# Two attention layers with modulation and residuals, pipelined over eight batches

A Trainium2 kernel in raw Bass, and a series of changes to it. Each change is traced through the code, then its result is given.

The kernel runs eight batches through a software pipeline whose `step(r, l, b, f, n)` holds five batches at five stages, and each step is divided into 16 slots. Four engines each run their own copy of the slot loop: the tensor engine does products and transposes into PSUM, the scalar and vector engines move results out, and the gpsimd engine prepares operands in SBUF. The sync engine issues the DMAs of each step without a slot loop. The working PSUM banks `ps_a`, `ps_b` and `ps_c` are handed from user to user by `use`, which waits for the recorded reader of the bank's previous content and records the next one. All other order between engines comes from counting semaphores, whose per-batch targets `at(batch, per_batch, more)` computes. An engine takes its slots in program order, so a wait holds back everything that engine has after it.

## The inputs

The reference program's inputs, by name, type and shape:

~~~text
x: float32 [8, 256, 512]
cond_2048: float32 [8, 512]
L0_cond_W_emb: float32 [512, 1024]
L0_cond_b_emb: float32 [1024]
L0_cond_g_norm: float32 [512]
L0_cond_W_qkv: float32 [512, 1536]
L0_cond_g_q: float32 [32]
L0_cond_g_k: float32 [32]
L0_cond_W_out: float32 [512, 512]
L1_cond_Wq: float32 [16, 256, 16]
L1_cond_Wk: float32 [16, 256, 16]
L1_cond_Wv: float32 [16, 256, 16]
L1_cond_Wo: float32 [256, 256]
~~~

## The kernel

This version passes the check below. Parts that the changes do not touch are left out, as marked.

~~~python
import concourse.bass as bass
from concourse import mybir
from contextlib import ExitStack
B, N, D, H, HD = 8, 256, 512, 16, 32
P = 128
NT = N // P
KC = D // P
G = 4
NG = H // G
NP = H // 2
S1, DK = 512, 16
ET, QT = N // P, S1 // P
SHIFT_ROW = 3 * HD
PAIR = 7 * HD
ODD = 3 * HD
EPS = 1e-6
NEG = 1e30
QKV_SLOTS = {0: 0, 1: 1, 2: 2, 3: 3, 4: 4, 5: 5}
STACK_SLOTS = {6: (0, 1), 7: (2, 3), 8: (4, 5), 9: (6, 7), 12: (8, 9), 13: (10, 11)}
STACK3_SLOTS = {0: (12, 13), 1: (14, 15)}
MAX_SLOTS = {8: (0, 1), 9: (2, 3), 10: (None, 4), 11: (5, 6), 12: (7,), 14: (8, 9), 15: (10, 11)}
MAX3_SLOTS = {2: (None, 12), 3: (13,), 4: (14,), 5: (15,)}
MAX_T_SLOTS = {6: 1, 14: 0}
XT_SLOTS = {10: 0, 11: 1}
WOUT_SLOTS = {6: 0, 7: 1}
PROJ1_SLOTS = {8: 0, 9: 1}
SCORE1_SLOTS = {10: 0, 11: 1, 12: 2, 13: 3}
E1T_SLOTS = {12: 0, 13: 1, 14: 2, 15: 3}
PV1_SLOTS = {13: 0, 14: 1, 15: 2}
NORM_SLOTS = {2: 0, 3: 1, 4: 2, 5: 3}
HI_SLOTS = {3: 0, 4: 1, 5: 2, 6: 3}
O_SPLIT_SLOTS = {8: 0, 9: 1, 13: 2}
PLACE_SLOT = 14
F32 = mybir.dt.float32
F32R = mybir.dt.float32r
ACT = mybir.ActivationFunctionType
ALU = mybir.AluOpType
AX = mybir.AxisListType
def at(batch, per_batch, more):
    return batch * per_batch + more
def wait(eng, sem, value):
    if not isinstance(value, int) or value > 0:
        eng.wait_ge(sem, value)
def maxima_of(slot, k, batch, slots):
    heads = slots.get(slot, ())[k:k + 1] if batch is not None else ()
    return [h for h in heads if h is not None]
def settle(eng, count, batch):
    if not isinstance(batch, int):
        eng.sem_inc(count, 1)
def f32(ap):
    return ap.bitcast(F32)
def build(nc, x, cond, W_emb, b_emb, g_norm, W_qkv, g_q, g_k, W_out, L1_Wq, L1_Wk, L1_Wv, L1_Wo, out):
    ctx = ExitStack()
    with ctx:
        def sb(name, shape, dt=F32, where=ctx):
            return where.enter_context(nc.sbuf_tensor(name, shape, dt))
        def sem(name):
            return ctx.enter_context(nc.semaphore(name))
# ... lines 59 to 124 left out
        def bank(name):
            return ctx.enter_context(nc.psum_tensor(name, [P, 512], F32))
        ps_logit = [bank(f"ps_logit{k}") for k in range(2)]
        ps_max = [bank(f"ps_max{k}") for k in range(2)]
        ps_o = bank("ps_o")
        ps_a, ps_b, ps_c = bank("ps_a"), bank("ps_b"), bank("ps_c")
        s_cond, s_rows, s_wout, s_wo1, s_w1, s_gains = map(
            sem, ["s_cond", "s_rows", "s_wout", "s_wo1", "s_w1", "s_gains"])
        s_wemb = [sem(f"s_wemb{k}") for k in range(KC)]
        s_wqkv = [sem(f"s_wqkv{k}") for k in range(KC)]
        s_x, s_resid, s_mask, s_out = map(sem, ["s_x", "s_resid", "s_mask", "s_out"])
        s_shift = [sem(f"s_shift{k}") for k in range(2)]
        s_const, s_ident, s_condT, s_condT_sb, s_mod_ps, s_mod_b, s_mod, s_wsplit, s_w1sb, s_wo1sb, s_gain = map(
            sem, ["s_const", "s_ident", "s_condT", "s_condT_sb", "s_mod_ps", "s_mod_b", "s_mod", "s_wsplit",
                  "s_w1sb", "s_wo1sb", "s_gain"])
        s_mod_rows, s_modT = sem("s_mod_rows"), sem("s_modT")
        s_whi, s_ones, s_ones1, s_wdiag = sem("s_whi"), sem("s_ones"), sem("s_ones1"), sem("s_wdiag")
        p_xT, p_qkv, p_stack, p_max, p_maxT, p_logit, p_o, p_wout = map(
            sem, ["p_xT", "p_qkv", "p_stack", "p_max", "p_maxT", "p_logit", "p_o", "p_wout"])
        p_proj1, p_vT, p_score1, p_eT, p_o1, p_out1 = map(
# ... lines 145 to 162 left out
        def steps(eng, step):
            step(None, None, None, None, 0)
            step(None, None, None, 0, 1)
            step(None, None, 0, 1, 2)
            step(None, 0, 1, 2, 3)
            with eng.Fori(2, B - 2) as i:
                step(i - 2, i - 1, i, i + 1, i + 2)
            step(B - 4, B - 3, B - 2, B - 1, None)
            step(B - 3, B - 2, B - 1, None, None)
            step(B - 2, B - 1, None, None, None)
            step(B - 1, None, None, None, None)
        @block.sync
        def _(sp):
            sp.dma_start(cond_in[:], cond).then_inc(s_cond, 16)
            sp.dma_start(rows_in[0:8, :], b_emb.rearrange("(c p) -> c p", p=P)).then_inc(s_rows, 16)
            sp.dma_start(rows_in[8:12, :], g_norm.rearrange("(c p) -> c p", p=P)).then_inc(s_rows, 16)
            w_emb_v = W_emb.rearrange("(c p) n -> p c n", p=P)
            def load_x(n):
                if not isinstance(n, int) or n > 0:
                    sp.wait_ge(p_xT, at(n, 2, 0))
                settle(sp, passed_sp, n)
                sp.dma_start(x_in[:], x[n].rearrange("(t p) d -> p t d", p=P)).then_inc(s_x, 16)
            def load_weights():
                for c in range(KC):
                    sp.dma_start(w_emb_in[:, c], w_emb_v[:, c]).then_inc(s_wemb[c], 16)
                w_qkv_v = W_qkv.rearrange("(c p) n -> p c n", p=P)
                for c in range(KC):
                    sp.dma_start(w_qkv_in[:, c], w_qkv_v[:, c]).then_inc(s_wqkv[c], 16)
                sp.dma_start(gq_bc[:], g_q.partition_broadcast(P)).then_inc(s_gains, 16)
                sp.dma_start(gk_bc[:], g_k.partition_broadcast(P)).then_inc(s_gains, 16)
                sp.dma_start(w_out_in[:], W_out.rearrange("(c p) n -> p c n", p=P)).then_inc(s_wout, 16)
                for k in range(2):
                    sp.dma_start(wo1_in[k * DK:(k + 1) * DK],
                                 L1_Wo.rearrange("(j i) n -> i j n", i=DK)).then_inc(s_wo1, 16)
                for k, w in enumerate((L1_Wq, L1_Wk, L1_Wv)):
                    sp.dma_start(w1_in[:, k], w[1].rearrange("(e p) d -> p e d", p=P)).then_inc(s_w1, 16)
            def shift_rows(half, batch):
                wait(sp, v_shift, at(batch, 2, half + 1))
                settle(sp, passed_sp, batch)
                h0 = half * (H // 2)
                wait(sp, p_logit, at(batch, H, -(H // 2)) if half == 0 else at(batch, H, 0))
                settle(sp, passed_sp, batch)
                for t in range(NT):
                    sp.dma_start(
                        f32(q_stack[SHIFT_ROW:SHIFT_ROW + 1, h0:h0 + H // 2, t * P:(t + 1) * P]),
                        f32(shift_T[half][t * (H // 2):(t + 1) * (H // 2), :]),
                    ).then_inc(s_shift[half], 16)
            def step(r, l, b, f, n):
                if n is not None:
                    load_x(n)
                    if isinstance(n, int) and n == 0:
                        load_weights()
                if l is not None and isinstance(l, int) and l == 0:
                    sp.wait_ge(s_wsplit, KC + 1)
                    sp.wait_ge(s_wo1sb, 1)
                    sp.wait_ge(s_w1sb, 7)
                if l is not None:
                    wait(sp, v_head1, at(l, 12, 0))
                    settle(sp, passed_sp, l)
                    wait(sp, v_k1, at(l, 1, 0))
                    settle(sp, passed_sp, l)
                    wait(sp, g_pad, at(l, 1, 0))
                    settle(sp, passed_sp, l)
                    sp.dma_start(mask_bc[:], cond[l].partition_broadcast(P)).then_inc(s_mask, 16)
                if r is not None:
                    sp.wait_ge(v_x2, at(r, 2, 2))
                    settle(sp, passed_sp, r)
                    sp.dma_start(out[r].rearrange("(t p) d -> p t d", p=P), x1[:]).then_inc(s_out, 16)
                if l is not None:
                    wait(sp, s_out, at(l, 16, 0))
                    settle(sp, passed_sp, l)
                    sp.dma_start(x1[:], x[l].rearrange("(t p) d -> p t d", p=P)).then_inc(s_resid, 16)
                if b is not None:
                    shift_rows(1, b)
                if f is not None:
                    shift_rows(0, f)
            steps(sp, step)
            sp.wait_ge(s_out, 16 * B)
        @block.gpsimd
        def _(pool):
# ... lines 243 to 253 left out
            def copy(dst, src):
                return g.tensor_scalar(dst, src, 1.0, 0.0, ALU.mult, ALU.add)
            def gains():
                pool.wait_ge(s_gains, 32)
                g.tensor_tensor(gain_bc[:], gq_bc[:], gk_bc[:], ALU.mult).then_inc(s_gain, 1)
                pool.wait_ge(s_gain, 1)
                g.tensor_scalar(gain_bc[:], gain_bc[:], HD ** -0.5, 0.0, ALU.mult, ALU.add).then_inc(s_gain, 1)
                pool.wait_ge(s_gain, 2)
            def stack_ones():
                pool.wait_ge(s_mod_ps, 2 * KC)
                pool.wait_ge(s_wsplit, KC)
                g.memset(f32(k_stack[SHIFT_ROW:SHIFT_ROW + 1, :, :]), 1.0).then_inc(s_ones, 1)
                pool.wait_ge(s_ones, 1)
            def out_diagonal():
                pool.wait_ge(s_wout, 16)
                for c in range(KC):
                    block_c = w_out_in[:, c, c * P:(c + 1) * P]
                    g.tensor_tensor(block_c, block_c, ident, ALU.add).then_inc(s_wdiag, 1)
            def layer1_weights():
                pool.wait_ge(s_w1, 48)
                for k in range(3):
                    g.tensor_copy(wq1[:, :, 32 * k:32 * k + DK], w1_in[:, 0]).then_inc(s_w1sb, 1)
                    g.tensor_copy(wk1[:, :, 32 * k:32 * k + DK], w1_in[:, 1]).then_inc(s_w1sb, 1)
                g.tensor_copy(wq1[:, :, 96:96 + DK], w1_in[:, 2]).then_inc(s_w1sb, 1)
            def modulation(n):
                wait(pool, a_xnT, at(n, 4, 0))
                settle(pool, passed_pool, n)
                pool.wait_ge(s_mod, 2)
                g.tensor_copy(mod_cur[:], mod_all[:, n]).then_inc(g_mod, 1)
            def x_normalise(n):
                pool.wait_ge(a_xy, at(n, 1, 1))
                settle(pool, passed_pool, n)
                g.tensor_tensor(x_t[:], x_y[:], x_y[:], ALU.mult).then_inc(g_xn, 1)
                g.tensor_scalar(x_ms[:], x_ms[:], 1.0, EPS, ALU.mult, ALU.add).then_inc(g_xn, 1)
                pool.wait_ge(g_xn, at(n, 5, 2))
                g.tensor_tensor(x_t[:], x_ms[:], x_t[:], ALU.mult).then_inc(g_xn, 1)
                pool.wait_ge(g_xn, at(n, 5, 3))
                settle(pool, passed_pool, n)
                g.tensor_scalar(x_t[:], x_t[:], -0.5, 1.5, ALU.mult, ALU.add).then_inc(g_xn, 1)
                pool.wait_ge(g_xn, at(n, 5, 4))
                g.tensor_tensor(x_y[:], x_y[:], x_t[:], ALU.mult).then_inc(g_xn, 1)
                pool.wait_ge(g_xn, at(n, 5, 5))
                settle(pool, passed_pool, n)
                for t in range(NT):
                    g.tensor_scalar(x_in[:, t], x_in[:, t], x_y[:, t:t + 1], 0.0, ALU.mult, ALU.add).then_inc(g_x, 1)
            def x_split(n):
                pool.wait_ge(a_xnT, at(n, 4, 4))
# ... lines 301 to 318 left out
            def k_gain(f, t):
                pool.wait_ge(a_sq, at(f, 4, 2 * t + 2))
                k = qk_raw[:, t, 1].rearrange("p (h d) -> p h d", d=HD)
                gain = gain_bc[:].unsqueeze(1).to_broadcast([P, H, HD])
                g.tensor_tensor(k, k, gain, ALU.mult).then_inc(g_kgain, 1)
# ... lines 324 to 332 left out
            def o_lo_part(b, grp):
                pool.wait_ge(a_ohi, at(b, NG, grp + 1))
                g.tensor_tensor(o_lo[:, grp], o_n[grp % 2][:], f32(o_hi[:, grp]), ALU.subtract).then_inc(g_olo, 1)
# ... lines 336 to 351 left out
            def step(r, l, b, f, n):
                if f is not None and isinstance(f, int) and f == 0:
                    gains()
                    stack_ones()
                if n is not None and isinstance(n, int) and n == 0:
                    x_normalise(n)
                    modulation(n)
                for s in range(H):
                    if b is not None and s == 0:
                        v_place(b, 1)
                    if l is not None and s == 1:
                        o_lo_part(l, NG - 1)
                    if f is not None and s in (1, 3):
                        k_gain(f, s // 2)
                    if f is not None and s in HI_SLOTS:
                        split(f, HI_SLOTS[s])
                    if l is not None and s == 4:
                        mask_bias(l)
                    if l is not None and s == 9:
                        k1_split(l)
                    if b is not None and s in O_SPLIT_SLOTS:
                        o_lo_part(b, O_SPLIT_SLOTS[s])
                    if n is not None and s == 8 and not (isinstance(n, int) and n == 0):
                        x_normalise(n)
                        modulation(n)
                    if n is not None and s == 12:
                        x_split(n)
                    if f is not None and s == PLACE_SLOT:
                        v_place(f, 0)
                if f is not None and isinstance(f, int) and f == 0:
                    out_diagonal()
                    layer1_weights()
            steps(pool, step)
        @block.scalar
        def _(act):
# ... lines 387 to 389 left out
            def weights_hi(c):
                act.wait_ge(s_wqkv[c], 16)
                a.activation(wqkv_hi[:, c], w_qkv_in[:, c], ACT.Copy).then_inc(s_whi, 1)
            def wout_hi_part():
                act.wait_ge(s_wdiag, KC)
                a.activation(wout_hi[:], w_out_in[:], ACT.Copy).then_inc(s_whi, 1)
# ... lines 396 to 407 left out
            def modulate(n, j):
                act.wait_ge(g_mod, at(n, 1, 1))
                act.wait_ge(p_xT, at(n, 2, j + 1))
                for c in (2 * j, 2 * j + 1):
                    a.activation(xn_T[:, c], ps_a[:, (c % 2) * N:(c % 2 + 1) * N], ACT.Identity,
                                 scale=mod_cur[:, c:c + 1], bias=mod_cur[:, KC + c:KC + c + 1]).then_inc(a_xnT, 1)
            def qk_out(f, j):
                t, k = j // 2, j % 2
                act.wait_ge(p_qkv, at(f, 6, j + 1))
                wait(act, g_split, at(f, 8, 0))
                a.activation(qk_raw[:, t, k], ps_a[:], ACT.Copy).then_inc(a_raw, 1)
# ... lines 419 to 438 left out
            def v_out(f, t):
                act.wait_ge(p_qkv, at(f, 6, 5 + t))
                wait(act, g_vpad, at(f, 2, 0))
                a.activation(v_raw[:, t], ps_a[:], ACT.Copy).then_inc(a_v, 1)
            def stack_out(f, j, ps):
                grp, k, t = j // 4, j // 2 % 2, j % 2
                dst = (q_stack, k_stack)[k]
                act.wait_ge(p_stack, at(f, 4 * NG, j + 1))
                a.activation(dst[0:SHIFT_ROW, grp * G:(grp + 1) * G, t * P:(t + 1) * P],
                             ps[0:SHIFT_ROW, :].rearrange("p (h n) -> p h n", h=G), ACT.Copy).then_inc(a_stack, 1)
            def exp(b, h):
                act.wait_ge(p_logit, at(b, H, h + 1))
                wait(act, p_o, at(b, H, h - 1))
                a.activation(e[h % 2][:].rearrange("p t n -> p (t n)"), ps_logit[h % 2][:],
                             ACT.Exp).then_inc(a_e, 1)
# ... lines 454 to 457 left out
                o = o_n[grp % 2][k * 2 * HD:(k + 1) * 2 * HD, :]
                a.activation(o, ps_o[2 * HD:4 * HD, 0:N], ACT.Ln).then_inc(a_oln, 1)
                act.wait_ge(a_oln, at(b, NP, pair + 1))
                a.activation(o, o, ACT.Exp, scale=-1.0).then_inc(a_oy, 1)
            def o_hi_part(b, grp):
                act.wait_ge(v_o, at(b, NP, 2 * grp + 2))
                wait(act, p_wout, at(b, 2, 0))
                a.activation(o_hi[:, grp], o_n[grp % 2][:], ACT.Copy).then_inc(a_ohi, 1)
            def q1_out(l):
                act.wait_ge(p_proj1, at(l, 2, 1))
                wait(act, p_score1, at(l, 4, 0))
                a.activation(q1, ps_c[0:96, :], ACT.Copy, scale=-(DK ** -0.5)).then_inc(a_q1, 1)
                wait(act, p_vT, at(l, 1, 0))
                a.activation(kv1[96:112], ps_c[96:112, :], ACT.Copy).then_inc(a_vT, 1)
            def v1_hi(l):
                act.wait_ge(p_vT, at(l, 1, 1))
                wait(act, p_o1, at(l, 4, 0))
                a.activation(v1[:, :, 0:DK], ps_b[:, 0:QT * DK].rearrange("p (t d) -> p t d", d=DK),
                             ACT.Copy).then_inc(a_v1, 1)
            def exp1(l, q):
                act.wait_ge(v_score1, at(l, 4, q + 1))
                a.activation(e1[q % 2][:], e1[q % 2][:], ACT.Exp, scale=-1.0,
                             bias=min1[:, q:q + 1]).then_inc(a_e1, 1)
            def e1_hi_out(l, q):
                act.wait_ge(p_eT, at(l, 4, q + 1))
                wait(act, p_o1, at(l, 4, q))
                a.activation(e1_hi[:].rearrange("p t n -> p (t n)"), ps_b[:], ACT.Copy).then_inc(a_e1hi, 1)
            def sums1_out(l, q):
                act.wait_ge(p_o1, at(l, 4, q + 1))
                if q == 0:
                    act.wait_ge(g_k1lo, at(l, 1, 1))
                a.activation(sums1[:, q * P:(q + 1) * P], ps_c[0:4 * DK, 0:P], ACT.Copy).then_inc(a_sums, 1)
            def step(r, l, b, f, n):
                if n is not None and isinstance(n, int) and n == 0:
                    x_squares(n, 0)
                    x_squares(n, 1)
                    x_rsqrt(n)
                    weights_hi(0)
                    weights_hi(1)
                if f is not None and isinstance(f, int) and f == 0:
                    act.wait_ge(s_gain, 2)
                for s in range(H):
                    if b is not None:
                        exp(b, s)
                    if s == 0 and l is not None:
                        o_reciprocal(l, NP - 1)
                    if b is not None and s % 2 == 0 and s >= 2:
                        o_reciprocal(b, s // 2 - 1)
                    if r is not None and s == 0:
                        sums1_out(r, 3)
                    if l is not None and s in PV1_SLOTS:
                        sums1_out(l, PV1_SLOTS[s])
                    if f is not None and QKV_SLOTS.get(s, 9) < 4:
                        qk_out(f, QKV_SLOTS[s])
                    if f is not None and 4 <= QKV_SLOTS.get(s, 9) < 6:
                        v_out(f, QKV_SLOTS[s] - 4)
                    if b is not None and s in STACK3_SLOTS:
                        stack_out(b, STACK3_SLOTS[s][0], ps_b)
                    if f is not None and s in STACK_SLOTS:
                        stack_out(f, STACK_SLOTS[s][0], ps_a)
                    if l is not None:
                        if s == 8:
                            q1_out(l)
                        if s == 10:
                            v1_hi(l)
                        if s in E1T_SLOTS:
                            e1_hi_out(l, E1T_SLOTS[s])
                        if s - 1 in SCORE1_SLOTS:
                            exp1(l, SCORE1_SLOTS[s - 1])
                    if f is not None and s in NORM_SLOTS:
                        qk_rsqrt(f, NORM_SLOTS[s])
                    if f is not None and QKV_SLOTS.get(s, 9) < 4:
                        qk_square(f, QKV_SLOTS[s])
                    if l is not None and s == 1:
                        o_hi_part(l, NG - 1)
                    if f is not None and s in HI_SLOTS:
                        qk_hi(f, HI_SLOTS[s])
                    if b is not None and s in O_SPLIT_SLOTS:
                        o_hi_part(b, O_SPLIT_SLOTS[s])
                    if n is not None and not (isinstance(n, int) and n == 0):
                        if s in (5, 6):
                            x_squares(n, s - 5)
                        if s == 7:
                            x_rsqrt(n)
                    if n is not None and s in XT_SLOTS:
                        modulate(n, XT_SLOTS[s])
                if n is not None and isinstance(n, int) and n == 0:
                    weights_hi(2)
                    weights_hi(3)
                if f is not None and isinstance(f, int) and f == 0:
                    wout_hi_part()
            steps(act, step)
        @block.vector
        def _(dve):
# ... lines 552 to 556 left out
            def all_modulations():
                dve.wait_ge(s_condT_sb, 2)
                dve.wait_ge(s_mod_ps, 2 * KC)
                for half in range(2):
                    v.tensor_copy(mod_rows[:, half * D:(half + 1) * D],
                                  (ps_b, ps_c)[half][0:B, :]).then_inc(s_mod_rows, 1)
                dve.wait_ge(s_modT, 1)
                v.tensor_tensor(mod_all[:].rearrange("p b c -> p c b"),
                                ps_b[:, 0:2 * KC * B].rearrange("p (c b) -> p c b", b=B),
                                biasgain_T[:, 0:8].unsqueeze(2).to_broadcast([P, 8, B]), ALU.add).then_inc(s_mod_b, 1)
                dve.wait_ge(s_mod_b, 1)
                v.tensor_scalar(mod_all[:, :, 0:KC], mod_all[:, :, 0:KC], 1.0, None, ALU.add).then_inc(s_mod, 1)
                dve.wait_ge(s_mod, 1)
                v.tensor_tensor(mod_all[:, :, 0:KC], mod_all[:, :, 0:KC],
                                biasgain_T[:, 8:12].unsqueeze(1).to_broadcast([P, B, KC]), ALU.mult).then_inc(s_mod, 1)
            def weights_lo(c):
                dve.wait_ge(s_whi, c + 1)
                v.tensor_tensor(wqkv_lo[:, c], w_qkv_in[:, c], f32(wqkv_hi[:, c]), ALU.subtract).then_inc(s_wsplit, 1)
            def more_weights():
                dve.wait_ge(s_whi, KC + 1)
                v.tensor_tensor(wout_lo[:], w_out_in[:], f32(wout_hi[:]), ALU.subtract).then_inc(s_wsplit, 1)
                dve.wait_ge(s_wo1, 32)
                v.tensor_reduce(wo1, wo1_in[:].rearrange("i j n -> i n j"), AX.X, ALU.add).then_inc(s_wo1sb, 1)
                dve.wait_ge(s_wsplit, KC + 1)
                dve.wait_ge(s_wo1sb, 1)
                dve.wait_ge(s_w1sb, 7)
                v.memset(f32(v1[:, :, 2 * DK:]), 1.0).then_inc(s_ones1, 1)
            def newton(y, ms, t, count, seen):
                v.tensor_tensor(t, y, y, ALU.mult).then_inc(count, 1)
                dve.wait_ge(count, seen(1))
                v.scalar_tensor_tensor(out=t, in0=ms, scalar=EPS, in1=t, op0=ALU.add, op1=ALU.mult).then_inc(count, 1)
                dve.wait_ge(count, seen(2))
                v.tensor_scalar(t, t, -0.5, 1.5, ALU.mult, ALU.add).then_inc(count, 1)
                dve.wait_ge(count, seen(3))
                return v.tensor_tensor(y, y, t, ALU.mult)
            def mean_squares(f, j):
                dve.wait_ge(a_sq, at(f, 4, j + 1))
                v.tensor_reduce(head_ms[:, j], squares[j % 2].rearrange("p (h d) -> p h d", d=HD),
                                AX.X, ALU.add).then_inc(v_ms, 1)
            def qk_norm(f, j):
                t, k = j // 2, j % 2
# ... lines 598 to 604 left out
                v.tensor_tensor(val, val, head_y[:, j].unsqueeze(2).to_broadcast([P, H, HD]),
                                ALU.mult).then_inc(v_qkn, 1)
            def stack_out(f, j, ps):
                grp, k, t = j // 4, j // 2 % 2, j % 2
                dst = (q_stack, k_stack)[k]
                dve.wait_ge(p_stack, at(f, 4 * NG, j + 1))
                v.tensor_copy(dst[0:SHIFT_ROW, grp * G:(grp + 1) * G, t * P:(t + 1) * P],
                              ps[0:SHIFT_ROW, :].rearrange("p (h n) -> p h n", h=G)).then_inc(v_stack, 1)
            def row_max(b, h):
                dve.wait_ge(p_max, at(b, H, h + 1))
                v.tensor_reduce(maxima[:, h // 8, :, h % 8], ps_max[h % 2][:].rearrange("p (t n) -> p t n", t=NT),
                                AX.X, ALU.max).then_inc(v_max, 1)
            def shift_out(batch, half):
                dve.wait_ge(p_maxT, at(batch, 2, half + 1))
                wait(dve, s_shift[half], at(batch, 32, 0))
                v.tensor_scalar(shift_T[half][:], (ps_a, ps_b)[half][0:H, 0:P], -1.0, None, ALU.mult).then_inc(v_shift, 1)
            def o_norm(b, pair):
                grp, k = pair // 2, pair % 2
                dve.wait_ge(a_oy, at(b, NP, pair + 1))
                o = o_n[grp % 2][k * 2 * HD:(k + 1) * 2 * HD, :]
                sums, dens = ps_o[0:2 * HD, 0:N], ps_o[2 * HD:4 * HD, 0:N]
                v.scalar_tensor_tensor(out=dens, in0=dens, scalar=-1.0, in1=o, op0=ALU.mult,
                                       op1=ALU.mult).then_inc(v_oy, 1)
                v.tensor_tensor(o, sums, o, ALU.mult).then_inc(v_oy, 1)
                dve.wait_ge(v_oy, at(b, 2 * NP, 2 * pair + 2))
                v.scalar_tensor_tensor(out=o, in0=dens, scalar=2.0, in1=o, op0=ALU.add,
                                       op1=ALU.mult).then_inc(v_o, 1)
            def x1_out(l, t):
                dve.wait_ge(p_wout, at(l, 2, t + 1))
                dve.wait_ge(s_resid, at(l, 16, 16))
                v.tensor_tensor(x1[:, t], ps_c[:], x1[:, t], ALU.add).then_inc(v_x1, 1)
            def q1_lo(l):
                dve.wait_ge(a_q1, at(l, 1, 1))
                dve.wait_ge(a_vT, at(l, 1, 1))
                v.scalar_tensor_tensor(out=q1[32:64], in0=ps_c[32:64, :], scalar=-(DK ** -0.5),
                                       in1=f32(q1[32:64]), op0=ALU.mult, op1=ALU.subtract).then_inc(v_q1, 1)
            def k1_mask(l):
                dve.wait_ge(p_proj1, at(l, 2, 2))
                dve.wait_ge(s_mask, at(l, 16, 16))
                wait(dve, v_head1, at(l, 12, 0))
                v.tensor_tensor(kv1[0:96], ps_b[0:96, :], mask_bc[0:96, :], ALU.mult).then_inc(v_k1, 1)
            def v1_lo(l):
                dve.wait_ge(a_v1, at(l, 1, 1))
                v.tensor_tensor(v1[:, :, DK:2 * DK], ps_b[:, 0:QT * DK].rearrange("p (t d) -> p t d", d=DK),
                                f32(v1[:, :, 0:DK]), ALU.subtract).then_inc(v_v1, 1)
            def score1(l, q):
                dve.wait_ge(p_score1, at(l, 4, q + 1))
                dve.wait_ge(g_pad, at(l, 1, 1))
                wait(dve, p_eT, at(l, 4, q - 1) if q >= 2 else at(l, 4, 0))
                settle(dve, passed_dve, l)
                v.tensor_tensor_reduce(out=e1[q % 2][:], in0=ps_c[:], in1=pad_bias[:], scale=1.0, scalar=3e38,
                                       op0=ALU.add, op1=ALU.min, accum_out=min1[:, q:q + 1]).then_inc(v_score1, 1)
            def e1_lo_out(l, q):
                dve.wait_ge(a_e1hi, at(l, 4, q + 1))
                v.tensor_tensor(e1_lo[:].rearrange("p t n -> p (t n)"), ps_b[:],
                                f32(e1_hi[:]).rearrange("p t n -> p (t n)"), ALU.subtract).then_inc(v_e1lo, 1)
            def head1_out(l, q):
                cols = slice(q * P, (q + 1) * P)
                dve.wait_ge(a_sums, at(l, 4, q + 1))
                wait(dve, p_out1, at(l, 2, 0))
                v.reciprocal(head1_T[:, cols], sums1[2 * DK:4 * DK, cols]).then_inc(v_head1, 1)
                dve.wait_ge(v_head1, at(l, 12, 3 * q + 1))
                v.tensor_tensor(head1_T[:, cols], head1_T[:, cols], sums1[0:2 * DK, cols], ALU.mult).then_inc(v_head1, 1)
                dve.wait_ge(v_head1, at(l, 12, 3 * q + 2))
                v.tensor_tensor(head1_T[:, cols], head1_T[:, cols], mask_bc[0:2 * DK, cols],
                                ALU.mult).then_inc(v_head1, 1)
            def x2_out(r, t):
                dve.wait_ge(p_out1, at(r, 2, t + 1))
                v.tensor_tensor(x1[:, t], (ps_b, ps_c)[t][:], x1[:, t], ALU.add).then_inc(v_x2, 1)
            def step(r, l, b, f, n):
                if n is not None and isinstance(n, int) and n == 0:
                    all_modulations()
                    weights_lo(0)
                    weights_lo(1)
                    weights_lo(2)
                    weights_lo(3)
                for s in range(H):
                    for h in maxima_of(s, 0, b, MAX3_SLOTS):
                        row_max(b, h)
                    for h in maxima_of(s, 0, f, MAX_SLOTS):
                        row_max(f, h)
                    if s == 6 and b is not None:
                        shift_out(b, 1)
                    if l is not None and s == 0:
                        o_norm(l, NP - 1)
                    if b is not None and s % 2 == 0 and s >= 2:
                        o_norm(b, s // 2 - 1)
                    if r is not None and s == 2:
                        head1_out(r, 3)
                    if f is not None and s in NORM_SLOTS:
                        qk_norm(f, NORM_SLOTS[s])
                    if f is not None and QKV_SLOTS.get(s, 9) < 4:
                        mean_squares(f, QKV_SLOTS[s])
                    if l is not None and s in WOUT_SLOTS:
                        x1_out(l, WOUT_SLOTS[s])
                    if r is not None and s == 3:
                        x2_out(r, 0)
                        x2_out(r, 1)
                    if l is not None:
                        if s == 9:
                            k1_mask(l)
                        if s == 10:
                            v1_lo(l)
                        if s in E1T_SLOTS:
                            e1_lo_out(l, E1T_SLOTS[s])
                    if s == 14 and f is not None:
                        shift_out(f, 0)
                    for h in maxima_of(s, 1, b, MAX3_SLOTS):
                        row_max(b, h)
                    for h in maxima_of(s, 1, f, MAX_SLOTS):
                        row_max(f, h)
                    if l is not None and s in SCORE1_SLOTS:
                        score1(l, SCORE1_SLOTS[s])
                    if l is not None and s in (14, 15):
                        head1_out(l, s - 14)
                    if b is not None and s in STACK3_SLOTS:
                        stack_out(b, STACK3_SLOTS[s][1], ps_c)
                    if f is not None and s in STACK_SLOTS:
                        stack_out(f, STACK_SLOTS[s][1], ps_b if s < 12 else ps_a)
                    if l is not None and s == 8:
                        q1_lo(l)
                    if r is not None and s == 0:
                        head1_out(r, 2)
                if f is not None and isinstance(f, int) and f == 0:
                    more_weights()
            steps(dve, step)
        @block.tensor
        def _(pe):
            mm, tr = nc.tensor.matmul, nc.tensor.transpose
# ... lines 734 to 739 left out
            def modulation_product():
# ... lines 741 to 747 left out
                for m in range(2 * KC):
                    ins = tr(ps_b[:, m * B:(m + 1) * B], mod_rows[:, m * P:(m + 1) * P], ident[0:B, 0:B])
                ins.then_inc(s_modT, 1)
            def product3(ps, a_hi_, a_lo_, w_hi_, w_lo_, toks, cols, part):
                todo = [(a, w, c) for c in range(KC) for a, w in ((a_hi_, w_hi_), (a_lo_, w_hi_), (a_hi_, w_lo_))]
                half = len(todo) // 2
# ... lines 754 to 757 left out
            freed = {"a": (s_condT_sb, 2), "b": (s_mod_b, 1), "c": (s_mod_rows, 2)}
            def use(name, reader, value):
                if freed[name] is not None:
                    wait(pe, *freed[name])
                freed[name] = (reader, value)
                return {"a": ps_a, "b": ps_b, "c": ps_c}[name]
            def x_T(n, j):
                ps = use("a", a_xnT, at(n, 4, 2 * j + 2))
                pe.wait_ge(g_x, at(n, 2, 2))
                for c in range(2):
                    for t in range(NT):
                        ins = tr(ps[:, c * N + t * P:c * N + (t + 1) * P],
                                 x_in[:, t, (2 * j + c) * P:(2 * j + c + 1) * P], ident)
                ins.then_inc(p_xT, 1)
            def qkv_product(f, j, part):
                t = j // 2 if j < 4 else j - 4
# ... lines 774 to 779 left out
                if part == 1:
                    ins.then_inc(p_qkv, 1)
            def out_product(l, t, part):
                if part == 0:
# ... lines 784 to 786 left out
                if part == 1:
                    ins.then_inc(p_wout, 1)
            def stack(f, j):
                grp, k, t = j // 4, j // 2 % 2, j % 2
# ... lines 791 to 793 left out
                for h in range(G):
                    ins = tr(ps[0:SHIFT_ROW, h * P:(h + 1) * P].bitcast(F32R), qk_split[:, k, t, grp * G + h, :],
                             ident_r[:])
                ins.then_inc(p_stack, 1)
            def max_logits(b, h):
                wait(pe, v_max, at(b, H, h - 1))
                pe.wait_ge(a_stack, at(b, 8, 2 * (h // G + 1)))
                pe.wait_ge(v_stack, at(b, 8, 2 * (h // G + 1)))
                for t in range(NT):
                    ins = mm(ps_max[h % 2][:, t * N:(t + 1) * N], q_stack[0:SHIFT_ROW, h, t * P:(t + 1) * P],
                             k_stack[0:SHIFT_ROW, h, :], start=True, stop=True)
                ins.then_inc(p_max, 1)
            def max_T(batch, half):
                ps = use("ab"[half], v_shift, at(batch, 2, half + 1))
                pe.wait_ge(v_max, at(batch, H, (half + 1) * (H // 2)))
                tr(ps[0:H, 0:P], maxima[:, half].rearrange("p t h -> p (t h)"), ident).then_inc(p_maxT, 1)
            def logits(b, h):
                wait(pe, a_e, at(b, H, h - 1))
                pe.wait_ge(s_shift[h // 8], at(b, 32, 32))
                for t in range(NT):
                    ins = mm(ps_logit[h % 2][:, t * N:(t + 1) * N], k_stack[:, h, t * P:(t + 1) * P],
                             q_stack[:, h, :], start=True, stop=True)
                ins.then_inc(p_logit, 1)
            def weighted_v(b, h):
                pair, odd = h // 2, h % 2
                if odd == 0:
                    wait(pe, v_o, at(b, NP, pair))
                pe.wait_ge(a_e, at(b, H, h + 1))
                pe.wait_ge(g_vpad, at(b, 2, 1 if pair < 6 else 2))
                for t in range(NT):
                    lhsT = v_pad[:, t, pair, odd * ODD:odd * ODD + P]
                    ins = mm(ps_o[:, 0:N], lhsT, e[h % 2][:, t, :],
                             start=(odd == 0 and t == 0), stop=(odd == 1 and t == NT - 1))
                ins.then_inc(p_o, 1)
            def project1(l, k):
                w, m = ((wq1, 112), (wk1, 96))[k]
                ps = use("cb"[k], (v_q1, v_k1)[k], at(l, 1, 1))
                pe.wait_ge(v_x1, at(l, 2, 2))
                for t in range(ET):
                    ins = mm(ps[0:m, :], w[:, t, :], x1[:, t, :], start=(t == 0), stop=(t == ET - 1))
                ins.then_inc(p_proj1, 1)
            def v1_T(l):
                ps = use("b", v_v1, at(l, 1, 1))
                pe.wait_ge(a_vT, at(l, 1, 1))
                settle(pe, passed_pe, l)
                for t in range(QT):
                    ins = tr(ps[:, t * DK:(t + 1) * DK], kv1[96:112, t * P:(t + 1) * P], ident[96:112, 96:112])
                ins.then_inc(p_vT, 1)
            def scores1(l, q):
                ps = use("c", v_score1, at(l, 4, q + 1))
                pe.wait_ge(v_q1, at(l, 1, 1))
                pe.wait_ge(g_k1lo, at(l, 1, 1))
                mm(ps[:], q1[:, q * P:(q + 1) * P], k1, start=True, stop=True).then_inc(p_score1, 1)
            def e1_transposes(l, q):
                ps = use("b", v_e1lo, at(l, 4, q + 1))
                pe.wait_ge(a_e1, at(l, 4, q + 1))
                for t in range(QT):
                    ins = tr(ps[:, t * P:(t + 1) * P], e1[q % 2][:, t * P:(t + 1) * P], ident)
                ins.then_inc(p_eT, 1)
            def weighted_v1(l, q):
                ps = use("c", a_sums, at(l, 4, q + 1))
                pe.wait_ge(v_e1lo, at(l, 4, q + 1))
                pe.wait_ge(v_v1, at(l, 1, 1))
                for t in range(QT):
                    mm(ps[:, 0:P], v1[:, t, :], e1_hi[:, t, :], start=(t == 0), stop=False)
                    ins = mm(ps[:, 0:P], v1[:, t, :], e1_lo[:, t, :], start=False, stop=(t == QT - 1))
                ins.then_inc(p_o1, 1)
            def out1(r, t):
                ps = use("bc"[t], v_x2, at(r, 2, t + 1))
                pe.wait_ge(v_head1, at(r, 12, 12))
                mm(ps[:], wo1[:, t * P:(t + 1) * P], head1_T, start=True, stop=True).then_inc(p_out1, 1)
            def step(r, l, b, f, n):
                if n is not None and isinstance(n, int) and n == 0:
# ... lines 867 to 881 left out
                for s in range(H):
                    def products(part):
                        if f is not None and s in QKV_SLOTS:
                            qkv_product(f, QKV_SLOTS[s], part)
                        if l is not None and s in WOUT_SLOTS:
                            out_product(l, WOUT_SLOTS[s], part)
                    def stacks(k):
                        if b is not None and s in STACK3_SLOTS:
                            stack(b, STACK3_SLOTS[s][k])
                        if f is not None and s in STACK_SLOTS:
                            stack(f, STACK_SLOTS[s][k])
                    def maxima_products(k):
                        for h in maxima_of(s, k, b, MAX3_SLOTS):
                            max_logits(b, h)
                        for h in maxima_of(s, k, f, MAX_SLOTS):
                            max_logits(f, h)
# ... lines 898 to 920 left out
                        e1_transposes(l, E1T_SLOTS[s])
                    if r is not None and s == 3:
                        out1(r, 0)
                        out1(r, 1)
                    maxima_products(1)
                    if l is not None:
                        if s in SCORE1_SLOTS:
                            scores1(l, SCORE1_SLOTS[s])
                    stacks(1)
                    if n is not None and s in XT_SLOTS:
                        x_T(n, XT_SLOTS[s])
            steps(pe, step)
_INS = ['x', 'cond_2048', 'L0_cond_W_emb', 'L0_cond_b_emb', 'L0_cond_g_norm', 'L0_cond_W_qkv', 'L0_cond_g_q',
        'L0_cond_g_k', 'L0_cond_W_out', 'L1_cond_Wq', 'L1_cond_Wk', 'L1_cond_Wv', 'L1_cond_Wo']
_OUT = ((B, N, D), 'float32')
def kernel(**inputs):
    import numpy as _np
    import concourse.bacc as _bacc
    from concourse import mybir as _mybir
# ... lines 940 to 942 left out
    for name in _INS:
        a = _np.ascontiguousarray(inputs[name])
        arrays[f"in_{name}_dram"] = a
        args.append(nc.dram_tensor(f"in_{name}_dram", a.shape, _mybir.dt.from_np(a.dtype), kind="ExternalInput").ap())
    shape, dtype = _OUT
    args.append(nc.dram_tensor("out_0_dram", shape, _mybir.dt.from_np(_np.dtype(dtype)), kind="ExternalOutput").ap())
# ... lines 949 to 952 left out
~~~

## The check

Each version is built for the chip and then run in the instruction-level simulator with its race detector on. The run must end, and the outputs must be finite and agree with the reference within bounds. A version can fail by a data race (a PSUM bank conflict among them), a semaphore race, a deadlock, NaN or inf, wrong values, a read of memory that it has not written, or a refusal by the build. The simulator fills memory that was never written with NaN and refuses most reads of bytes that still belong to an earlier tile.

## Change 1, to the kernel above

~~~diff
--- before.py
+++ after.py
@@ -464,7 +464,7 @@
                 wait(act, p_wout, at(b, 2, 0))
                 a.activation(o_hi[:, grp], o_n[grp % 2][:], ACT.Copy).then_inc(a_ohi, 1)
             def q1_out(l):
-                act.wait_ge(p_proj1, at(l, 2, 1))
+                act.wait_ge(p_proj1, at(l, 2, 2))
                 wait(act, p_score1, at(l, 4, 0))
                 a.activation(q1, ps_c[0:96, :], ACT.Copy, scale=-(DK ** -0.5)).then_inc(a_q1, 1)
                 wait(act, p_vT, at(l, 1, 0))
@@ -516,7 +516,7 @@
                     if f is not None and s in STACK_SLOTS:
                         stack_out(f, STACK_SLOTS[s][0], ps_a)
                     if l is not None:
-                        if s == 8:
+                        if s == 9:
                             q1_out(l)
                         if s == 10:
                             v1_hi(l)
~~~

The change makes q1_out wait for both projections of the batch on p_proj1 instead of the first, and moves it on the scalar engine from slot 8 to slot 9. Two things are to be checked: whether project1(l, 1) can be issued without anything the vector engine does after q1_lo in slot 8, and whether ps_c keeps the query projection until q1_out and q1_lo have read it.

project1(l, 1) belongs to slot 9. It waits for `pe.wait_ge(v_x1, at(l, 2, 2))`, posted by x1_out in slots 6 and 7, and takes bank b. The reader bank b waits for is stack_out(f, 5, ps_b) of slot 8, printed before q1_lo. max_logits of heads 2 and 3 needs v_max 16f + 1 and 16f + 2, posted by row_max of heads 0 and 1 in slot 8. weighted_v up to head 9 needs v_o 8b + 4, posted by o_norm(b, 3) in slot 8. All of these stand before q1_lo, so project1(l, 1) is issued while q1_lo waits. On the scalar engine q1_out now stands behind exp(b, 9), which needs weighted_v up to head 7 and the shift rows that shift_out(b, 1) prepares in slot 6, and behind stack_out(f, 6, ps_a), whose bank was last read by the scalar engine's stack_out(f, 4, ps_a) in slot 8. Neither needs q1_lo, so q1_out then releases it.

project1(l, 0) records v_q1 at l + 1 as the reader of ps_c, and project1(l, 1) writes ps_b. The next write to ps_c is scores1(l, 0) in slot 10, behind `pe.wait_ge(v_q1, at(l, 1, 1))`. q1_lo posts that count, and it starts only after a_q1 and a_vT, the two reads in q1_out. Both readers are finished before ps_c changes.

Verdict: it passes the check.

Result: the version passed the check.

## Change 2, to the kernel above

~~~diff
--- before.py
+++ after.py
@@ -701,7 +701,7 @@
                         x2_out(r, 0)
                         x2_out(r, 1)
                     if l is not None:
-                        if s == 9:
+                        if s == 8:
                             k1_mask(l)
                         if s == 10:
                             v1_lo(l)
@@ -721,7 +721,9 @@
                         stack_out(b, STACK3_SLOTS[s][1], ps_c)
                     if f is not None and s in STACK_SLOTS:
                         stack_out(f, STACK_SLOTS[s][1], ps_b if s < 12 else ps_a)
-                    if l is not None and s == 8:
+                    for h in maxima_of(s, 2, f, MAX_SLOTS):
+                        row_max(f, h)
+                    if l is not None and s == 9:
                         q1_lo(l)
                     if r is not None and s == 0:
                         head1_out(r, 2)
~~~

The change moves k1_mask to slot 8 and q1_lo to slot 9 on the vector engine, and adds a third row_max position to each slot. Two things are to be checked: whether ps_c and q1 stay intact until q1_lo reads them in slot 9, and whether the tensor engine can finish project1(l, 1) without a v_stack or v_max increment that follows k1_mask.

project1(l, 0) fills ps_c in slot 8. The next product there, scores1(l, 0) in slot 10, waits for v_q1 at l + 1, which q1_lo itself posts. q1 is next written by q1_out of the following batch, behind `wait(act, p_score1, at(l, 4, 0))`. Both buffers stay intact through slot 9.

The first step with an l is `step(None, 0, 1, 2, 3)`, so f = 2. In slot 8 the vector engine now meets k1_mask before stack_out(f, 5, ps_b). k1_mask waits for p_proj1 to reach 2, and project1(0, 0) has posted 1. v_stack stands at 18: 16 from batches 0 and 1, and two from slots 6 and 7.

The second p_proj1 increment is project1(0, 1)'s, in slot 9. It takes bank b, whose content is still to be read by stack_out(f, 5, ps_b), so it waits for v_stack 19. That increment is queued behind k1_mask, and the Trainium skill's page "PSUM — Partial Sum Buffer" calls the VectorE queue strict FIFO. The third row_max position names no head and changes nothing. The tensor and vector engines wait for each other.

Verdict: it deadlocks.

Result: the version deadlocked.

~~~text
DeadlockException: Deadlock detected!
simulate(): machine quiescent with 8 timeline(s) still parked — deadlock:
  Core 0: PE waits for DVE, DVE waits for PE.
  The program has branches, so an instruction said to be still to come may never run.
  Core 0: PE is stuck at I-4287 (EventSemaphore, just before kernel.py:835): v_stack (Sem176) is 18 and must be >= 19. DVE I-2372 (TensorCopy, kernel.py:611) would add 1, but comes 3 instructions after I-2367, where DVE is stuck; 21 more instructions would add to it.
  Core 0: DVE is stuck at I-2367 (EventSemaphore, just before kernel.py:645): p_proj1 (Sem145) is 1 and must be >= 2. PE I-4289 (Matmult, kernel.py:835) would add 1, but comes 2 instructions after I-4287, where PE is stuck; 8 more instructions would add to it.
[cut]
~~~

## Change 3, on top of change 1

~~~diff
--- before.py
+++ after.py
@@ -23,7 +23,7 @@
 MAX_T_SLOTS = {6: 1, 14: 0}
 XT_SLOTS = {10: 0, 11: 1}
 WOUT_SLOTS = {6: 0, 7: 1}
-PROJ1_SLOTS = {8: 0, 9: 1}
+PROJ1_SLOTS = {8: 1, 9: 0}
 SCORE1_SLOTS = {10: 0, 11: 1, 12: 2, 13: 3}
 E1T_SLOTS = {12: 0, 13: 1, 14: 2, 15: 3}
 PV1_SLOTS = {13: 0, 14: 1, 15: 2}
@@ -132,7 +132,7 @@
             sem, ["s_cond", "s_rows", "s_wout", "s_wo1", "s_w1", "s_gains"])
         s_wemb = [sem(f"s_wemb{k}") for k in range(KC)]
         s_wqkv = [sem(f"s_wqkv{k}") for k in range(KC)]
-        s_x, s_resid, s_mask, s_out = map(sem, ["s_x", "s_resid", "s_mask", "s_out"])
+        s_x, s_resid, s_last_resid, s_mask, s_out = map(sem, ["s_x", "s_resid", "s_last_resid", "s_mask", "s_out"])
         s_shift = [sem(f"s_shift{k}") for k in range(2)]
         s_const, s_ident, s_condT, s_condT_sb, s_mod_ps, s_mod_b, s_mod, s_wsplit, s_w1sb, s_wo1sb, s_gain = map(
             sem, ["s_const", "s_ident", "s_condT", "s_condT_sb", "s_mod_ps", "s_mod_b", "s_mod", "s_wsplit",
@@ -171,6 +171,8 @@
             step(B - 3, B - 2, B - 1, None, None)
             step(B - 2, B - 1, None, None, None)
             step(B - 1, None, None, None, None)
+        def residual(batch):
+            return x_in if isinstance(batch, int) and batch == B - 1 else x1
         @block.sync
         def _(sp):
             sp.dma_start(cond_in[:], cond).then_inc(s_cond, 16)
@@ -212,6 +214,9 @@
                     load_x(n)
                     if isinstance(n, int) and n == 0:
                         load_weights()
+                if l is not None and isinstance(l, int) and l == B - 1:
+                    sp.wait_ge(p_xT, 2 * B)
+                    sp.dma_start(residual(l)[:], x[l].rearrange("(t p) d -> p t d", p=P)).then_inc(s_last_resid, 16)
                 if l is not None and isinstance(l, int) and l == 0:
                     sp.wait_ge(s_wsplit, KC + 1)
                     sp.wait_ge(s_wo1sb, 1)
@@ -227,8 +232,8 @@
                 if r is not None:
                     sp.wait_ge(v_x2, at(r, 2, 2))
                     settle(sp, passed_sp, r)
-                    sp.dma_start(out[r].rearrange("(t p) d -> p t d", p=P), x1[:]).then_inc(s_out, 16)
-                if l is not None:
+                    sp.dma_start(out[r].rearrange("(t p) d -> p t d", p=P), residual(r)[:]).then_inc(s_out, 16)
+                if l is not None and not (isinstance(l, int) and l == B - 1):
                     wait(sp, s_out, at(l, 16, 0))
                     settle(sp, passed_sp, l)
                     sp.dma_start(x1[:], x[l].rearrange("(t p) d -> p t d", p=P)).then_inc(s_resid, 16)
@@ -631,18 +636,21 @@
                                        op1=ALU.mult).then_inc(v_o, 1)
             def x1_out(l, t):
                 dve.wait_ge(p_wout, at(l, 2, t + 1))
-                dve.wait_ge(s_resid, at(l, 16, 16))
-                v.tensor_tensor(x1[:, t], ps_c[:], x1[:, t], ALU.add).then_inc(v_x1, 1)
+                if isinstance(l, int) and l == B - 1:
+                    dve.wait_ge(s_last_resid, 16)
+                else:
+                    dve.wait_ge(s_resid, at(l, 16, 16))
+                v.tensor_tensor(residual(l)[:, t], ps_c[:], residual(l)[:, t], ALU.add).then_inc(v_x1, 1)
             def q1_lo(l):
                 dve.wait_ge(a_q1, at(l, 1, 1))
                 dve.wait_ge(a_vT, at(l, 1, 1))
                 v.scalar_tensor_tensor(out=q1[32:64], in0=ps_c[32:64, :], scalar=-(DK ** -0.5),
                                        in1=f32(q1[32:64]), op0=ALU.mult, op1=ALU.subtract).then_inc(v_q1, 1)
             def k1_mask(l):
-                dve.wait_ge(p_proj1, at(l, 2, 2))
+                dve.wait_ge(p_proj1, at(l, 2, 1))
                 dve.wait_ge(s_mask, at(l, 16, 16))
                 wait(dve, v_head1, at(l, 12, 0))
-                v.tensor_tensor(kv1[0:96], ps_b[0:96, :], mask_bc[0:96, :], ALU.mult).then_inc(v_k1, 1)
+                v.tensor_tensor(kv1[0:96], ps_c[0:96, :], mask_bc[0:96, :], ALU.mult).then_inc(v_k1, 1)
             def v1_lo(l):
                 dve.wait_ge(a_v1, at(l, 1, 1))
                 v.tensor_tensor(v1[:, :, DK:2 * DK], ps_b[:, 0:QT * DK].rearrange("p (t d) -> p t d", d=DK),
@@ -670,7 +678,7 @@
                                 ALU.mult).then_inc(v_head1, 1)
             def x2_out(r, t):
                 dve.wait_ge(p_out1, at(r, 2, t + 1))
-                v.tensor_tensor(x1[:, t], (ps_b, ps_c)[t][:], x1[:, t], ALU.add).then_inc(v_x2, 1)
+                v.tensor_tensor(residual(r)[:, t], (ps_b, ps_c)[t][:], residual(r)[:, t], ALU.add).then_inc(v_x2, 1)
             def step(r, l, b, f, n):
                 if n is not None and isinstance(n, int) and n == 0:
                     all_modulations()
@@ -701,7 +709,7 @@
                         x2_out(r, 0)
                         x2_out(r, 1)
                     if l is not None:
-                        if s == 9:
+                        if s == 8:
                             k1_mask(l)
                         if s == 10:
                             v1_lo(l)
@@ -721,7 +729,9 @@
                         stack_out(b, STACK3_SLOTS[s][1], ps_c)
                     if f is not None and s in STACK_SLOTS:
                         stack_out(f, STACK_SLOTS[s][1], ps_b if s < 12 else ps_a)
-                    if l is not None and s == 8:
+                    for h in maxima_of(s, 2, f, MAX_SLOTS):
+                        row_max(f, h)
+                    if l is not None and s == 9:
                         q1_lo(l)
                     if r is not None and s == 0:
                         head1_out(r, 2)
@@ -827,10 +837,10 @@
                 ins.then_inc(p_o, 1)
             def project1(l, k):
                 w, m = ((wq1, 112), (wk1, 96))[k]
-                ps = use("cb"[k], (v_q1, v_k1)[k], at(l, 1, 1))
+                ps = use("c", (v_q1, v_k1)[k], at(l, 1, 1))
                 pe.wait_ge(v_x1, at(l, 2, 2))
                 for t in range(ET):
-                    ins = mm(ps[0:m, :], w[:, t, :], x1[:, t, :], start=(t == 0), stop=(t == ET - 1))
+                    ins = mm(ps[0:m, :], w[:, t, :], residual(l)[:, t, :], start=(t == 0), stop=(t == ET - 1))
                 ins.then_inc(p_proj1, 1)
             def v1_T(l):
                 ps = use("b", v_v1, at(l, 1, 1))
@@ -927,6 +937,7 @@
                         if s in SCORE1_SLOTS:
                             scores1(l, SCORE1_SLOTS[s])
                     stacks(1)
+                    maxima_products(2)
                     if n is not None and s in XT_SLOTS:
                         x_T(n, XT_SLOTS[s])
             steps(pe, step)
~~~

The change computes the key projection before the query projection, both in ps_c, adds a third maxima position, and keeps the last batch's residual in x_in under s_last_resid. Two things are to be checked: whether ps_c holds the matching projection whenever k1_mask, q1_out and q1_lo read it, and whether every earlier access to x_in has ended once p_xT reaches 2 * B.

`PROJ1_SLOTS = {8: 1, 9: 0}` issues the key projection first. It needs v_x1 2l + 2, posted in slots 6 and 7, posts p_proj1 2l + 1 and records v_k1 for bank c. k1_mask waits for exactly that count in slot 8 and posts v_k1. Only then does `use("c", (v_q1, v_k1)[k], at(l, 1, 1))` admit the query projection, which posts 2l + 2, the count q1_out waits for. q1_lo follows a_q1 and a_vT, and scores1 waits for v_q1 before rewriting ps_c. Each reader finds its own projection, and no wait points at work queued behind it.

x_normalise updates both halves of x_in and posts g_x twice; x_T waits for `pe.wait_ge(g_x, at(n, 2, 2))`, and its two calls read columns 0:256 and 256:512. The Trainium skill's page "TensorE: Matmul & The Clock Gate" says MATMULs complete in program order, so p_xT 16 follows the last transpose of batch 7. load_x already reuses x_in on the same count. x1_out waits for s_last_resid 16, and r = 6 keeps x1, so x_in is free and then properly filled.

Verdict: it passes the check.

Result: the version passed the check.

## Change 4, on top of change 3

~~~diff
--- before.py
+++ after.py
@@ -23,7 +23,7 @@
 MAX_T_SLOTS = {6: 1, 14: 0}
 XT_SLOTS = {10: 0, 11: 1}
 WOUT_SLOTS = {6: 0, 7: 1}
-PROJ1_SLOTS = {8: 1, 9: 0}
+PROJ1_SLOTS = {8: 0, 9: 1}
 SCORE1_SLOTS = {10: 0, 11: 1, 12: 2, 13: 3}
 E1T_SLOTS = {12: 0, 13: 1, 14: 2, 15: 3}
 PV1_SLOTS = {13: 0, 14: 1, 15: 2}
~~~

The change swaps the entries of PROJ1_SLOTS, so that the query projection is issued in slot 8 and the key projection in slot 9. Two things are to be checked: whether ps_c holds the key projection when the p_proj1 wait in k1_mask passes, and whether the v_q1 wait of project1(l, 1) can be met while q1_out waits for both p_proj1 increments.

With the query projection first, p_proj1 reaches 2l + 1 while ps_c holds the query. k1_mask waits for `dve.wait_ge(p_proj1, at(l, 2, 1))`, so it masks query rows 0:96 into kv1 and posts v_k1. This is a wrong value, but it stops no engine.

Take l = 0, f = 2. project1(0, 1) in slot 9 asks for bank c again, whose recorded reader is v_q1 at 1; v_q1 is 0. Only q1_lo posts it, after `dve.wait_ge(a_q1, at(l, 1, 1))`. a_q1 comes from q1_out, which waits for `act.wait_ge(p_proj1, at(l, 2, 2))`, that is 2. p_proj1 stands at 1, and its second increment belongs to project1(0, 1) itself.

The vector engine does not even reach q1_lo: row_max(f, 3) precedes it in slot 9 and needs p_max 36, a product `maxima_products(1)` issues late in the slot where the tensor engine has stopped. The wrong kv1 would be used by scores1 in slot 10, which is never reached, so the circular wait is met first.

Verdict: it deadlocks.

Result: the version deadlocked.

~~~text
DeadlockException: Deadlock detected!
simulate(): machine quiescent with 11 timeline(s) still parked — deadlock:
  Core 0: PE waits for DVE, DVE waits for PE.
  The program has branches, so an instruction said to be still to come may never run.
  Core 0: PE is stuck at I-4287 (EventSemaphore, just before kernel.py:843): v_q1 (Sem183) is 0 and must be >= 1. DVE I-2381 (TensorScalarPtr, kernel.py:647) would add 1, but comes 3 instructions after I-2376, where DVE is stuck; 4 more instructions would add to it.
  Core 0: DVE is stuck at I-2376 (TensorReduce, kernel.py:620): p_max (Sem141) is 35 and must be >= 36. PE I-4300 (Matmult, kernel.py:813) would add 1, but comes 10 instructions after I-4287, where PE is stuck; 44 more instructions would add to it.
[cut]
~~~

## Change 5, on top of change 3

~~~diff
--- before.py
+++ after.py
@@ -18,7 +18,7 @@
 QKV_SLOTS = {0: 0, 1: 1, 2: 2, 3: 3, 4: 4, 5: 5}
 STACK_SLOTS = {6: (0, 1), 7: (2, 3), 8: (4, 5), 9: (6, 7), 12: (8, 9), 13: (10, 11)}
 STACK3_SLOTS = {0: (12, 13), 1: (14, 15)}
-MAX_SLOTS = {8: (0, 1), 9: (2, 3), 10: (None, 4), 11: (5, 6), 12: (7,), 14: (8, 9), 15: (10, 11)}
+MAX_SLOTS = {8: (0, 1), 9: (2, 3), 10: (None, 4), 11: (5, 6), 12: (7,), 14: (None, 8, 9), 15: (10, 11)}
 MAX3_SLOTS = {2: (None, 12), 3: (13,), 4: (14,), 5: (15,)}
 MAX_T_SLOTS = {6: 1, 14: 0}
 XT_SLOTS = {10: 0, 11: 1}
~~~

The change moves heads 8 and 9 in slot 14 of MAX_SLOTS from the first and second positions to the second and third. Two things are to be checked: whether max_logits rewrites each ps_max bank only after row_max has read its previous head, and whether the new order leaves no circular wait among max_T, shift_out, head1_out and the two row_max calls.

max_logits writes `ps_max[h % 2]` behind `wait(pe, v_max, at(b, H, h - 1))`. Head 8 goes to bank 0 and waits for v_max 16f + 7, which covers head 6, the bank's previous head. Head 9 goes to bank 1 and waits for 16f + 8, which covers head 7. The vector engine still takes heads in order: 7 in slot 12, 8 and 9 at positions 1 and 2 of slot 14, 10 in slot 15, where max_logits waits for 16f + 9. Each bank is read before it is rewritten.

In slot 14 shift_out(f, 0) now comes before row_max(f, 8). It needs max_T(f, 0), which waits for v_max 16f + 8, complete in slot 12, and for ps_a, last read by the stack_out calls of slot 13. head1_out(l, 0) stands between the two row_max calls; its a_sums 4l + 1 comes from sums1_out(l, 0) in slot 13. The products of heads 8 and 9 also need a_stack and v_stack 8f + 6, both posted in slot 13, and `maxima_products(2)` issues head 9. No wait points at anything later on the vector engine, so no circle forms.

Verdict: it passes the check.

Result: the version passed the check.
